# A change to a kernel

A Trainium2 kernel in raw Bass. Each change is traced through the code before it is run; then its result is given, and at the end why.

## The inputs

From the reference program:

~~~python
kernel_name = 'mk_macaron_d1_jaxref_r8_8a7b65'
~~~

The reference program's inputs, by name, type and shape:

~~~text
L0_attn_x: float32 [8, 512, 128]
L0_attn_miu_x: float32 [1, 1, 128]
L0_attn_lambda_: float32 [5, 1, 1, 128]
L0_attn_A_lora: float32 [128, 160]
L0_attn_B_lora: float32 [5, 32, 128]
L0_attn_td_miu: float32 [1, 1, 128]
L0_attn_td_A: float32 [128, 64]
L0_attn_td_B: float32 [64, 128]
L0_attn_u: float32 [2, 64]
L0_attn_Wr: float32 [128, 128]
L0_attn_Wk: float32 [128, 128]
L0_attn_Wv: float32 [128, 128]
L0_attn_Wg: float32 [128, 128]
L0_attn_Wo: float32 [128, 128]
L0_attn_gn_gamma: float32 [128]
L0_attn_gn_beta: float32 [128]
L0_ffn_ln1_w: float32 [128]
L0_ffn_ln1_b: float32 [128]
L0_ffn_w_qkv: float32 [128, 384]
L0_ffn_w_proj: float32 [128, 128]
L0_ffn_ln2_w: float32 [128]
L0_ffn_ln2_b: float32 [128]
L0_ffn_gate_w: float32 [128, 8]
L0_ffn_gate_b: float32 [8]
L0_ffn_w1: float32 [8, 128, 512]
L0_ffn_w2: float32 [8, 512, 128]
~~~

## The kernel

This version passes the check below. Parts that the changes do not touch are left out, as marked.

~~~python
from contextlib import ExitStack
import concourse.bass as bass
from concourse import mybir
F32 = mybir.dt.float32
BF16 = mybir.dt.bfloat16
I32 = mybir.dt.int32
ALU = mybir.AluOpType
ACT = mybir.ActivationFunctionType
AX_X = mybir.AxisListType.X
ds = bass.ds
P = 128
B, T = 8, 512
TOK = B * T
NT = TOK // P
# ... lines 15 to 25 left out
E, HID = 8, 512
HC = HID // P
SLOTS = TOK // P + E
EPS = 1e-5
RING = 4
SL = 8
ST = NT // SL
SW = ST * P
LATE = 24
def own(nc, name):
    return f"{name}_{nc.next_id()}"
class Phase(ExitStack):
    def __init__(self, nc):
        super().__init__()
        self.nc, self.semaphores = nc, []
    def semaphore(self, name):
        self.semaphores.append(self.nc.alloc_semaphore(own(self.nc, name)))
        return self.semaphores[-1]
# ... lines 44 to 49 left out
    for sem, value in waits:
        eng.wait_ge(sem, value)
    eng.sem_inc(passed, 1)
def pipeline(eng, count, stages, step, unroll=2):
# ... lines 54 to 61 left out
def after(eng, sem, j, back=0, per=1):
    if not isinstance(j, int) or j - back >= 0:
        eng.wait_ge(sem, (j - back + 1) * per)
def after_same_parity(eng, sem, j, i, back=0, per=16):
    if not isinstance(j, int) or j - back >= 0:
        eng.wait_ge(sem, (j - back - i) * (per // 2) + per)
class LayerNorm:
    def __init__(self, nc, ctx, name, tiles, eps, width=P, bufs=1):
        self.nc, self.tiles, self.eps, self.width, self.bufs = nc, tiles, eps, width, bufs
        def sb(what, shape, dt=F32):
            return ctx.enter_context(nc.sbuf_tensor(own(nc, f"{name}_{what}"), shape, dt))
        self.total, self.mean = sb("total", [P, tiles]), sb("mean", [P, tiles])
        self.square_sum, self.power = sb("square_sum", [P, tiles]), sb("power", [P, tiles])
        self.square = sb("square", [P, tiles, width])
        self.var, self.rstd = sb("var", [P, bufs, tiles]), sb("rstd", [P, bufs, tiles])
        self.centered = [sb(f"centered{i}", [P, tiles, width]) for i in range(bufs)]
        def sem(what):
            return ctx.semaphore(f"{name}_{what}")
# ... lines 80 to 82 left out
        self.var_ready, self.done = sem("var_ready"), sem("done")
    def wide(self, a):
        return a.unsqueeze(2).broadcast_to([P, self.tiles, self.width])
    def start(self, pool):
        self.nc.gpsimd.memset(self.power[:], -0.5).then_inc(self.done, 1)
    def center(self, vec, n, src, i=0):
# ... lines 89 to 96 left out
    def squares(self, act, n, i=0):
        act.wait_ge(self.is_centered, n + 1)
        self.nc.scalar.activation(self.square[:], self.centered[i][:], ACT.Square).then_inc(self.is_squared, 1)
    def variance(self, vec, n, i=0):
# ... lines 101 to 108 left out
    def power_(self, pool, n, i=0):
        pool.wait_ge(self.var_ready, n + 1)
        pool.wait_ge(self.done, n + 1)
        self.nc.gpsimd.tensor_tensor(self.rstd[:, i, :], self.var[:, i, :], self.power[:],
                                     ALU.pow).then_inc(self.pool_step, 1)
    def scale(self, pool, n, dst, i=0, *waits):
        self.power_(pool, n, i)
        wait_apart(pool, self.passed, (self.pool_step, n + 1), *waits)
        self.nc.gpsimd.tensor_tensor(dst, self.centered[i][:], self.wide(self.rstd[:, i, :]), ALU.mult).then_inc(self.done, 1)
    def scale_on_vector(self, vec, n, dst, i=0):
        vec.wait_ge(self.pool_step, n + 1)
        self.nc.vector.tensor_tensor(dst, self.centered[i][:], self.wide(self.rstd[:, i, :]), ALU.mult).then_inc(self.done, 1)
    def wait_done(self, eng, n):
        eng.wait_ge(self.done, n + 2)
    def done_free(self, eng, n):
        eng.wait_ge(self.done, n + 1)
def slices_of(x_dram):
    return x_dram.rearrange("b t c -> (b t) c").rearrange("(n p) c -> p n c", p=P)
def tiles_of(dram):
    return dram.rearrange("(n p) c -> p n c", p=P)
def load_constants(nc, ctx, d, x_all, padding, xs):
    s = {}
    def sb(name, shape, dt=F32):
        s[name] = ctx.enter_context(nc.sbuf_tensor(own(nc, name), shape, dt))
        return s[name]
    def column(name):
        return d["L0_ffn_" + name].rearrange("(c a) -> c a", a=1)
    first = [(sb("ident", [P, P]), d["ident"]), (sb("w_qkv", [P, 3 * P]), d["w_qkv"]),
             (sb("ln1_w", [P, 1]), column("ln1_w")), (sb("ln1_b", [P, 1]), column("ln1_b"))]
    rest = [(sb("w_proj", [P, P]), d["L0_ffn_w_proj"]),
            (sb("ln2_w", [P, 1]), column("ln2_w")), (sb("ln2_b", [P, 1]), column("ln2_b")),
            (sb("gate_w", [P, E]), d["L0_ffn_gate_w"]),
            (sb("gate_b", [P, E]), d["L0_ffn_gate_b"].rearrange("(a e) -> a e", a=1).broadcast_to([P, E])),
            (sb("below", [P, P]), d["below"]),
            (sb("counts", [P, SLOTS]), d["counts"]), (sb("restart", [P, E * NT]), d["restart"]),
            (sb("token", [P, NT]), d["token"])]
# ... lines 145 to 149 left out
    rest += [(sb("A_lora", [P, 5 * LORA]), d[a + "A_lora"]), (sb("td_A", [P, HS]), d[a + "td_A"]),
# ... lines 151 to 154 left out
             (sb("gn_w", [P, 1]), d[a + "gn_gamma"].rearrange("(c a) -> c a", a=1)),
             (sb("gn_b", [P, 1]), d[a + "gn_beta"].rearrange("(c a) -> c a", a=1)),
             (sb("level_masks", [P, DIAG_LEVELS + 1, BLOCK], I32), d["level_masks"])]
    sb("B_lora", [P, 4, P])
    sb("gn_w_half", [P, 1])
# ... lines 160 to 165 stand in the diff
    x_slices = slices_of(d["L0_attn_x"])
    def load_rest(sp):
        with sp.Fori(1, SL // 2) as pair:
            for i in range(2):
# ... lines 170 to 176 stand in the diff
        if part < E:
# ... lines 178 to 193 stand in the diff
            for dst, src in first:
                sp.dma_start(dst[:], src).then_inc(loaded, 16)
            for i in range(2):
                here = slice(i * ST, (i + 1) * ST)
                sp.dma_start(x_all[:, here, :], x_slices[:, here, :]).then_inc(s["x_loaded"][i], 16)
            sp.wait_ge(loaded, 16 * len(first))
            sp.wait_ge(zeros_set, 3)
        @block.vector
        def _(vec):
            vec.wait_ge(loaded, 16 * len(first))
            nc.vector.memset(s["ones"][:], 1.0).then_inc(cast, 1)
            vec.wait_ge(cast, 1)
# ... lines 206 to 213 stand in the diff
        def sb(name, shape, dt=F32):
            return ctx.enter_context(nc.sbuf_tensor(own(nc, name), shape, dt))
        sems = []
        def sem(name):
            x = ctx.semaphore(name)
            sems.append(x)
            return x
        def sbs(name, shape, dt=F32):
            return [sb(f"{name}{i}", shape, dt) for i in range(2)]
        def sem(name):
            return ctx.semaphore(name)
        lna = LayerNorm(nc, ctx, "lna", ST, EPS, bufs=2)
        lnb = LayerNorm(nc, ctx, "lnb", ST, EPS, bufs=2)
# ... lines 227 to 234 left out
        with nc.Block() as block:
            @block.sync
            def _(sp):
                def step(j, i, present):
                    o = 1 - i
                    if present(3):
                        for k, dram in (("q", qd), ("k", kd)):
                            after(sp, low[k], j, 3)
                            sp.dma_start(dram.rearrange("(c i) h t -> (i h) c t", i=DK)[:, :, ds((j - 3) * SW, SW)],
                                         parts[k][o][:].bitcast(F32)).then_inc(stored[k][o], 16)
# ... lines 245 to 247 left out
                for k in "qk":
                    for i in range(2):
                        sp.wait_ge(stored[k][i], 16 * SL // 2)
# ... lines 251 to 273 left out
            def _(act):
                a = nc.scalar
                def step(j, i, present):
# ... lines 277 to 286 left out
                    if present(2):
                        after(act, turned, j, 2)
                        after(act, made["v"], j, 4)
                        a.activation(hT[i][:], psT[i], ACT.Identity, bias=s["ln1_b"][:, 0:1],
                                     scale=s["ln1_w"][:, 0:1]).then_inc(h_ready, 1)
# ... lines 292 to 301 left out
                def step(j, i, present):
                    o = 1 - i
                    if present(0):
                        lna.scale(pool, j, z_all[:, ds(j * ST, ST), :], i)
                    if present(1):
                        free = [] if isinstance(j, int) and j < 3 else [(turned, j - 2)]
                        lnb.scale(pool, j - 1, zn[o][:], o, *free)
# ... lines 309 to 334 left out
def attention_phase(nc, ps, s, v_all, y_all, qd, kd, load=None):
    with Phase(nc) as ctx:
        def sb(name, shape, dt=F32):
            return ctx.enter_context(nc.sbuf_tensor(own(nc, name), shape, dt))
        def sem(name):
            return ctx.semaphore(name)
# ... lines 341 to 393 left out
        with nc.Block() as block:
# ... lines 395 to 587 left out
            def _(act):
# ... lines 589 to 599 left out
                def copy_o(count):
                    act.wait_ge(o_turned, count)
                    if not (isinstance(count, int) and count == 1):
                        act.wait_ge(o_done, count - 1)
                    a.activation(o_rows[:], ring("o").rearrange("p (q h w) -> p q h w", q=TPB, h=GROUP)[:, :, :, 0:DK + 1],
                                 ACT.Copy).then_inc(o_copied, 1)
                keep_rows(0, 1)
                def step(b, g, first, last):
                    G = NG * b + g
                    for u in range(TPB):
# ... lines 610 to 616 left out
                        for n, h in enumerate(E_ORDER):
# ... lines 618 to 620 left out
                            a.activation(probs[u % 2][:, h, :], ring("e", u, n), ACT.Exp,
                                         scale=float(DK) ** -0.5).then_inc(e_read, 1)
# ... lines 623 to 626 left out
            def _(vec):
# ... lines 628 to 631 left out
                def reduce_pair(i, u, pair, group):
                    vec.wait_ge(s_ready, 8 * group + 2 * u + pair + 1)
                    if u == 0 and pair == 0 and not (isinstance(group, int) and group < 2):
                        vec.wait_ge(split_done, group - 1)
                    v.tensor_reduce(maxima[i][:, :, pair, u:u + 1], psS[:, 2 * pair:2 * pair + 2, :], AX_X,
# ... lines 637 to 641 left out
                def step(b, g, first, last):
                    G = NG * b + g
                    ahead = not (last and g >= NG - 2)
                    for u in range(TPB):
                        if ahead:
# ... lines 647 to 653 stand in the diff
        def sem(name):
# ... lines 655 to 844 stand in the diff
        def sem(name):
            return ctx.semaphore(name)
        xT, hidT, w1_now = sb("xT", [P, P]), sb("hidT", [P, HC, P]), sb("w1_now", [P, HID])
        x_turned, xT_kept = sem("x_turned"), sem("xT_kept")
        first_done, hidT_kept, w1_staged = sem("first_done"), sem("hidT_kept"), sem("w1_staged")
        xt = [ctx.enter_context(nc.sbuf_tensor(own(nc, f"xt{i}"), [P, P + 1], F32)) for i in range(RING)]
        x_loaded = [sem(f"x_loaded{i}") for i in range(RING)]
        yt = [ctx.enter_context(nc.sbuf_tensor(own(nc, f"yt{i}"), [P, P], F32)) for i in range(RING)]
        number = [ctx.enter_context(nc.sbuf_tensor(own(nc, f"number{i}"), [P, 1], I32)) for i in range(RING)]
        passed, numbered = sem("passed"), sem("numbered")
        second_done, y_kept, y_stored = sem("second_done"), sem("y_kept"), [sem(f"y_stored{i}") for i in range(RING)]
        psX, psH, psY = ([ps[:, 2 * k + i, :] for i in range(2)] for k in range(3))
        with nc.Block() as block:
# ... lines 858 to 864 stand in the diff
                    for i in range(RING):
                        sp.wait_ge(x_turned, RING * (turn - 1) + i + 1)
                        sp.wait_ge(numbered, RING * (turn - 1) + i + 1)
                        load(RING * turn + i, i)
            @block.tensor
            def _(pe):
                t = nc.tensor
                def step(j, slot, present):
                    i = slot % 2
                    o = 1 - i
                    if present(2):
                        second_expert = pe.value_load(expert[0:1, ds(j - 2, 1)], min_val=0, max_val=E - 1)
                    if present(0):
                        pe.wait_ge(x_loaded[slot], (16 // RING) * (j - slot) + 16)
                        after(pe, xT_kept, j, 2)
                        t.transpose(psX[i][:, 0:P], xt[slot][:, 0:P], s["ident"][:]).then_inc(x_turned, 1)
# ... lines 881 to 897 left out
            def _(act):
                a = nc.scalar
                def step(j, i, present):
                    i %= 2
                    o = 1 - i
                    if present(0):
                        after(act, x_turned, j, 0)
                        after(act, first_done, j, 2)
                        a.activation(xT[i][:], psX[i][:, 0:P], ACT.Identity, bias=s["ln2_b"][:, 0:1],
                                     scale=s["ln2_w"][:, 0:1]).then_inc(xT_kept, 1)
                    if present(1):
                        after(act, first_done, j, 1)
                        after(act, second_done, j, 3)
                        a.activation(hidT[o][:].rearrange("p c t -> p (c t)"), psH[o], ACT.Gelu_apprx_tanh).then_inc(hidT_kept, 1)
# ... lines 912 to 946 left out
def combine_phase(nc, x_all, y_all, ys, out):
    with Phase(nc) as ctx:
        y_loaded = [ctx.semaphore(f"y_loaded{j}") for j in range(SL)]
        added, stored = ctx.semaphore("added"), ctx.semaphore("stored")
# ... lines 951 to 953 left out
            def _(sp):
                for j, here in enumerate(slices):
                    sp.dma_start(y_all[:, here, :], tiles_of(ys)[:, here, :]).then_inc(y_loaded[j], 16)
            @block.vector
            def _(vec):
                for j, here in enumerate(slices):
                    vec.wait_ge(y_loaded[j], 16)
                    nc.vector.scalar_tensor_tensor(x_all[:, here, :], y_all[:, here, :], 0.5, x_all[:, here, :],
                                                   ALU.mult, ALU.add).then_inc(added, 1)
            @block.scalar
            def _(act):
                for j, here in enumerate(slices):
                    act.wait_ge(added, j + 1)
                    act.dma_start(slices_of(out)[:, here, :], x_all[:, here, :]).then_inc(stored, 16)
                act.wait_ge(stored, 16 * SL)
def load_outputs(sp, y_all, ys, y_loaded):
    def step(j, i, present):
        here = ds(j * ST, ST)
        after_same_parity(sp, y_loaded[i], j, i, 2)
        sp.dma_start(y_all[:, here, :], tiles_of(ys)[:, here, :]).then_inc(y_loaded[i], 16)
    pipeline(sp, SL, 0, step)
class Signal:
    def __init__(self, nc, ctx, name, per=1):
        self.sem, self.per = ctx.semaphore(name), per
# ... lines 978 to 993 left out
        ln = LayerNorm(nc, ctx, "lnr", ST, EPS, bufs=2)
        normed = [ctx.enter_context(nc.sbuf_tensor(own(nc, f"r_normed{i}"), [P, ST, P], F32)) for i in range(2)]
        y_loaded = [ctx.semaphore(f"y_loaded{i}") for i in range(2)]
        added, turned, kept, zero = (ctx.semaphore(n) for n in ("added", "r_turned", "r_kept", "r_zero"))
        with nc.Block() as block:
            @block.sync
            def _(sp):
                load_outputs(sp, y_all, ys, y_loaded)
# ... lines 1002 to 1029 left out
            def _(pool):
                ln.start(pool)
                nc.gpsimd.memset(zT[:, :, 0:1], 0.0).then_inc(zero, 1)
                def step(j, i, present):
                    ln.power_(pool, j, i)
                pipeline(pool, SL, 0, step)
# ... lines 1036 to 1042 left out
                            last = nc.tensor.transpose(ps[:, i, q * P:(q + 1) * P], normed[i][:, q, :], s["ident"][:])
# ... lines 1044 to 1047 left out
        def sb(name, shape, dt=F32):
            return ctx.enter_context(nc.sbuf_tensor(own(nc, "r_" + name), shape, dt))
        def two(name, shape, dt=F32):
# ... lines 1051 to 1060 left out
        q0, k0, ru, v_rows, decay, gate = (two("q0", [P, T]), two("k0", [P, T]), two("ru", [P, T]),
                                           two("v_rows", [P, TPB, P]), two("decay", [P, T]), two("gate", [P, T]))
# ... lines 1063 to 1105 left out
        started, halved = ctx.semaphore("r_started"), ctx.semaphore("r_halved")
# ... lines 1107 to 1120 left out
            def _(vec):
                nc.vector.tensor_scalar(s["gn_w_half"][:], s["gn_w"][:], 0.5, None, ALU.mult).then_inc(halved, 1)
                nc.vector.tensor_scalar(s["gn_b_half"][:], s["gn_b"][:], 0.5, None, ALU.mult).then_inc(halved, 1)
                vec.wait_ge(halved, 2)
# ... lines 1125 to 1346 left out
                def project(b, bank, weights, f, made, rows=P):
                    mixed_ready.wait(pe, b, f + 1)
                    t.matmul(ps[0:rows, bank, :], weights, mixed[f][:], start=True, stop=True).then_inc(made.sem, 1)
# ... lines 1350 to 1478 left out
ORDER = (("scan", "start"), ("mix", "lora"), ("tail", "norm"), ("scan", "level1"), ("mix", "shift0"),
# ... lines 1480 to 1484 left out
def program(nc, d, out):
    with Phase(nc) as ctx:
        def sb(name, shape, dt=F32):
            return ctx.enter_context(nc.sbuf_tensor(own(nc, name), shape, dt))
        ps = ctx.enter_context(nc.psum_tensor("ps", [P, 8, 512], F32))
        x_all, z_all = sb("x_all", [P, NT, P]), sb("z_all", [P, NT, P])
        rows = sb("rows", [P, NT, P + 1])
# ... lines 1492 to 1516 stand in the diff
        'L0_attn_u', 'L0_attn_gn_gamma', 'L0_attn_gn_beta', 'L0_ffn_gate_w', 'L0_ffn_gate_b', 'L0_ffn_w1', 'L0_ffn_w2']
def kernel(**inputs):
    import numpy as _np
    import concourse.bacc as _bacc
# ... lines 1521 to 1524 left out
    def give(name, a):
        a = _np.ascontiguousarray(a)
        arrays[f"in_{name}"] = a
        d[name] = nc.dram_tensor(f"in_{name}", a.shape, _mybir.dt.from_np(a.dtype), kind="ExternalInput").ap()
# ... lines 1529 to 1539 left out
    give("counts", _np.tile(_np.arange(SLOTS, dtype=_np.float32), (P, 1)))
    give("token", _np.arange(TOK, dtype=_np.float32).reshape(NT, P).T)
    give("restart", _np.tile((_np.arange(E * NT) % NT != 0).astype(_np.float32), (P, 1)))
# ... lines 1543 to 1552 left out
~~~

## The check

Each version is built for the chip and then run in the instruction-level simulator with its race detector on. The run must end, and the outputs must be finite and agree with the reference within bounds. A version can fail by a data race, a semaphore race, a deadlock, NaN or inf, wrong values, a read of memory that it has not written, or a refusal by the build. The simulator fills memory that was never written with NaN and refuses most reads of bytes that still belong to an earlier tile. The race detector takes semaphore waits and drains, with what follows from them, as order. Queue order serves between TensorE's matmuls and transposes, except in the row-tile case below; on another engine it does not order a compute instruction's write after an earlier compute instruction's read, whatever the distance. It also counts as data races, when nothing orders them, two engines on one PSUM bank and 32-partition quadrant, reads included; two matmuls from different row tiles of one tiling mode into one bank and quadrant; and two Pool instructions in which different Q7 cores both read or both write the same 16 partitions, the cores being counted from each operand's start partition. A wait on an engine's compute instruction covers its earlier compute instructions. Most reads of SBUF or PSUM bytes last written under another tensor's name are refused, padding included.

## Change 1, to the kernel above

~~~diff
--- before.py
+++ after.py
@@ -160,6 +160,7 @@
     sb("gn_b_half", [P, 1])
     sb("ones", [P, P])
     loaded, rest_loaded = ctx.semaphore("constants_loaded"), ctx.semaphore("rest_loaded")
+    s["padding"] = padding
     s["x_loaded"] = [ctx.semaphore("x_loaded0"), ctx.semaphore("x_loaded1")]
     cast = ctx.semaphore("ident_cast")
     zeros_set, zeroed = ctx.semaphore("zeros_set"), ctx.semaphore("zeroed")
@@ -170,7 +171,6 @@
                 sp.wait_ge(s["x_loaded"][i], 16 * pair)
                 here = ds((2 * pair + i) * ST, ST)
                 sp.dma_start(x_all[:, here, :], x_slices[:, here, :]).then_inc(s["x_loaded"][i], 16)
-    padded = [(copy, i) for copy in xs for i in range(0, SLOTS, NT // 4)]
     def load_late(sp, part):
         for dst, src in rest[part::LATE]:
             sp.dma_start(dst[:], src).then_inc(rest_loaded, 16)
@@ -178,16 +178,15 @@
             sp.dma_start(s["w1"][:, part, :], d["L0_ffn_w1"][part]).then_inc(rest_loaded, 16)
             sp.dma_start(s["w2"][:, part, :, :],
                          d["L0_ffn_w2"][part].rearrange("(k c) d -> c k d", c=P)).then_inc(rest_loaded, 16)
-        elif part < E + len(padded):
-            copy, i = padded[part - E]
-            sp.dma_start(tiles_of(copy)[:, i:i + NT // 4, :], padding[:, 0:NT // 4, :]).then_inc(zeroed, 16)
-        elif part < E + len(padded) + 4:
-            f = part - E - len(padded)
+        elif part == E:
+            sp.dma_start(tiles_of(xs[E * (TOK + P):, :]), padding[:]).then_inc(zeroed, 16)
+        elif part <= E + 4:
+            f = part - E - 1
             at = slice(f * LORA, (f + 1) * LORA)
             sp.dma_start(s["B_lora"][at, f, :], d[a + "B_lora"][f]).then_inc(rest_loaded, 16)
     def wait_rest(sp):
         sp.wait_ge(rest_loaded, 16 * (len(rest) + 2 * E + 4))
-        sp.wait_ge(zeroed, 16 * len(padded))
+        sp.wait_ge(zeroed, 16)
     with nc.Block() as block:
         @block.sync
         def _(sp):
@@ -206,8 +205,8 @@
         @block.gpsimd
         def _(pool):
             nc.gpsimd.memset(s["B_lora"][:], 0.0).then_inc(zeros_set, 1)
-            nc.gpsimd.memset(padding[:, 0:NT // 4, 0:P], 0.0).then_inc(zeros_set, 1)
-            nc.gpsimd.memset(padding[:, 0:NT // 4, P:], float(TOK)).then_inc(zeros_set, 1)
+            nc.gpsimd.memset(padding[:, :, 0:P], 0.0).then_inc(zeros_set, 1)
+            nc.gpsimd.memset(padding[:, :, P:], float(TOK)).then_inc(zeros_set, 1)
     return s, load_rest, load_late, wait_rest
 def qkv_phase(nc, ps, s, x_all, z_all, v_all, qd, kd, load=None):
     with Phase(nc) as ctx:
@@ -647,7 +646,14 @@
                             for pair in range(PAIRS):
                                 reduce_pair(g % 2, u, pair, G + 2)
                 bodies(vec, step)
-def project_phase(nc, ps, s, x_all, z_all, y_all, logits):
+class Count:
+    def __init__(self, sem):
+        self.sem, self.n = sem, 0
+    def mark(self, ins):
+        self.n += 1
+        ins.then_inc(self.sem, 1)
+        return self.n
+def project_phase(nc, ps, s, x_all, z_all, rows, expert, first_row, xs):
     with Phase(nc) as ctx:
         def sb(name, shape, dt=F32):
             return ctx.enter_context(nc.sbuf_tensor(own(nc, name), shape, dt))
@@ -655,190 +661,272 @@
             return ctx.semaphore(name)
         def sbs(name, shape, dt=F32):
             return [sb(f"{name}{i}", shape, dt) for i in range(2)]
-        ln = LayerNorm(nc, ctx, "ln2", ST, EPS, bufs=2)
-        y_in, normed = sbs("y_in", [P, ST, P]), sbs("normed", [P, ST, P])
-        yT, h2T, x1 = sbs("yT", [P, SW]), sbs("h2T", [P, SW]), sb("x1", [P, ST, P])
-        y_loaded, norm_stored = [sem("y_loaded0"), sem("y_loaded1")], [sem("norm_stored0"), sem("norm_stored1")]
-        y_turned, y_kept, projected, x1_ready, halved = (
-            sem("y_turned"), sem("y_kept"), sem("projected"), sem("x1_ready"), sem("halved"))
-        h_turned, h_kept, gated, logits_kept = sem("h_turned"), sem("h_kept"), sem("gated"), sem("logits_kept")
+        yT, h2T = sbs("yT", [P, SW]), sbs("h2T", [P, SW])
+        x1 = [sb(f"x1{i}", [P, ST, P]) for i in range(3)]
+        stats, moments = sb("stats", [P, ST, 6]), sbs("moments", [P, ST, 2])
+        power, var, rstd = sb("power", [P, ST]), sbs("var", [P, ST]), sbs("rstd", [P, ST])
+        power_set, var_ready, rstd_ready = sem("power_set"), sem("var_ready"), sem("rstd_ready")
+        index, base = sb("index", [P, E]), sb("base", [P, E])
+        logit, best, equal = sb("logit", [P, ST, E]), sb("best", [P, ST]), sb("equal", [P, ST, E])
+        one_hot, place, run = sbs("one_hot", [P, ST + 1, E]), sb("place", [P, ST, E]), sbs("run", [P, E])
+        slot_f, slot = sb("slot_f", [P, ST]), sb("slot", [P, NT], I32)
+        total, above, tiles, ends, delta = (sb("total", [P, E]), sb("above", [P, E, NT]), sb("tiles", [P, E]),
+                                            sb("ends", [P, E]), sb("delta", [P, E]))
+        edge, over, crossed, row_f = sb("edge", [P, NT]), sb("over", [P, SLOTS, E]), sb("crossed", [P, SLOTS]), sb("row_f", [P, SLOTS])
+        pad_slot = sb("pad_slot", [P, E], I32)
+        numbered, y_turned, y_kept, projected = sem("numbered"), sem("y_turned"), sem("y_kept"), sem("projected")
+        x1_ready, halved, normed = sem("x1_ready"), sem("halved"), sem("normed")
+        h_turned, h_kept, gated, one_hot_ready = sem("h_turned"), sem("h_kept"), sem("gated"), sem("one_hot_ready")
+        ranked, placed, pads_ready, scattered = sem("ranked"), sem("placed"), sem("pads_ready"), sem("scattered")
+        vector_step = sem("vector_step")
         psY, psP, psH = ([ps[:, 2 * m + i, :] for i in range(2)] for m in range(3))
         psL = [ps[:, 6 + i, 0:ST * E] for i in range(2)]
+        psR = [ps[:, 6 + i, 2 * ST * E:(3 * ST + 1) * E] for i in range(2)]
+        c = s["counts"]
+        def tiles_in(j):
+            return slice(j * ST, (j + 1) * ST)
         with nc.Block() as block:
-            @block.sync
-            def _(sp):
-                def step(j, i, present):
-                    o = 1 - i
-                    if present(0):
-                        after(sp, y_turned, j, 2)
-                        sp.dma_start(y_in[i][:], y_all[:, ds(j * ST, ST), :]).then_inc(y_loaded[i], 16)
-                    if present(2):
-                        ln.wait_done(sp, j - 2)
-                        sp.dma_start(y_all[:, ds((j - 2) * ST, ST), :], normed[i][:]).then_inc(norm_stored[i], 16)
-                pipeline(sp, SL, 2, step)
-                for i in range(2):
-                    sp.wait_ge(norm_stored[i], 16 * SL // 2)
             @block.tensor
             def _(pe):
                 t = nc.tensor
-                def step(j, i, present):
-                    o = 1 - i
-                    if present(1):
-                        after(pe, y_kept, j, 1)
-                        after(pe, x1_ready, j, 3)
-                        for q in range(ST):
-                            last = t.matmul(psP[o][:, q * P:(q + 1) * P], yT[o][:, q * P:(q + 1) * P], s["w_proj"][:],
-                                            start=True, stop=True)
-                        last.then_inc(projected, 1)
-                    if present(0):
-                        after_same_parity(pe, y_loaded[i], j, i)
-                        after(pe, y_kept, j, 2)
-                        for q in range(ST):
-                            last = t.transpose(psY[i][:, q * P:(q + 1) * P], y_in[i][:, q, :], s["ident"][:])
-                        last.then_inc(y_turned, 1)
-                    if present(3):
-                        after(pe, h_kept, j, 3)
-                        after(pe, logits_kept, j, 5)
-                        for q in range(ST):
-                            last = t.matmul(psL[o][:, q * E:(q + 1) * E], h2T[o][:, q * P:(q + 1) * P], s["gate_w"][:],
-                                            start=True, stop=True)
-                        last.then_inc(gated, 1)
-                    if present(2):
-                        ln.wait_done(pe, j - 2)
-                        after(pe, h_kept, j, 4)
-                        for q in range(ST):
-                            last = t.transpose(psH[i][:, q * P:(q + 1) * P], normed[i][:, q, :], s["ident"][:])
-                        last.then_inc(h_turned, 1)
-                pipeline(pe, SL, 3, step)
+                def project(j):
+                    pe.wait_ge(y_kept, j + 1)
+                    if j >= 2:
+                        pe.wait_ge(x1_ready, j - 1)
+                    for q in range(ST):
+                        last = t.matmul(psP[j % 2][:, q * P:(q + 1) * P], yT[j % 2][:, q * P:(q + 1) * P], s["w_proj"][:],
+                                        start=True, stop=True)
+                    last.then_inc(projected, 1)
+                def turn_y(j):
+                    if j >= 2:
+                        pe.wait_ge(y_kept, j - 1)
+                    for q in range(ST):
+                        last = t.transpose(psY[j % 2][:, q * P:(q + 1) * P], rows[:, j * ST + q, 0:P], s["ident"][:])
+                    last.then_inc(y_turned, 1)
+                def gate(j):
+                    pe.wait_ge(h_kept, j + 1)
+                    if j >= 2:
+                        pe.wait_ge(placed, j - 1)
+                    for q in range(ST):
+                        last = t.matmul(psL[j % 2][:, q * E:(q + 1) * E], h2T[j % 2][:, q * P:(q + 1) * P], s["gate_w"][:],
+                                        start=True, stop=True)
+                    last.then_inc(gated, 1)
+                def turn_h(j):
+                    pe.wait_ge(normed, j + 1)
+                    if j >= 2:
+                        pe.wait_ge(h_kept, j - 1)
+                    for q in range(ST):
+                        last = t.transpose(psH[j % 2][:, q * P:(q + 1) * P], rows[:, j * ST + q, 0:P], s["ident"][:])
+                    last.then_inc(h_turned, 1)
+                def rank(j):
+                    hot = one_hot[j % 2][:].rearrange("p t e -> p (t e)")
+                    pe.wait_ge(one_hot_ready, j + 1)
+                    t.matmul(psR[j % 2], s["below"][:], hot, start=True, stop=False)
+                    for back in range(1, ST + 1):
+                        last = t.matmul(psR[j % 2][:, back * E:], s["ones"][:], hot[:, 0:(ST + 1 - back) * E],
+                                        start=False, stop=(back == ST))
+                    last.then_inc(ranked, 1)
+                for k in range(SL + 5):
+                    if 1 <= k <= SL:
+                        project(k - 1)
+                    if k < SL:
+                        turn_y(k)
+                    if 4 <= k < SL + 4:
+                        gate(k - 4)
+                    if 3 <= k < SL + 3:
+                        turn_h(k - 3)
+                    if 5 <= k:
+                        rank(k - 5)
             @block.scalar
             def _(act):
                 a = nc.scalar
-                def step(j, i, present):
-                    o = 1 - i
-                    if present(0):
-                        after(act, y_turned, j)
-                        after(act, projected, j, 2)
-                        a.activation(yT[i][:], psY[i], ACT.Copy).then_inc(y_kept, 1)
-                    if present(1):
-                        ln.squares(act, j - 1, o)
-                    if present(2):
-                        after(act, h_turned, j, 2)
-                        after(act, gated, j, 4)
-                        a.activation(h2T[i][:], psH[i], ACT.Identity, bias=s["ln2_b"][:, 0:1],
+                a.activation(rows[:, :, P:], s["token"][:].unsqueeze(2), ACT.Copy).then_inc(numbered, 1)
+                for k in range(SL + 3):
+                    if k < SL:
+                        act.wait_ge(y_turned, k + 1)
+                        if k >= 2:
+                            act.wait_ge(projected, k - 1)
+                        a.activation(yT[k % 2][:], psY[k % 2], ACT.Copy).then_inc(y_kept, 1)
+                    if k >= 3:
+                        j = k - 3
+                        act.wait_ge(h_turned, j + 1)
+                        if j >= 2:
+                            act.wait_ge(gated, j - 1)
+                        a.activation(h2T[j % 2][:], psH[j % 2], ACT.Identity, bias=s["ln2_b"][:, 0:1],
                                      scale=s["ln2_w"][:, 0:1]).then_inc(h_kept, 1)
-                pipeline(act, SL, 2, step)
             @block.vector
             def _(vec):
                 v = nc.vector
-                def step(j, i, present):
-                    o = 1 - i
-                    if present(1):
-                        here = ds((j - 1) * ST, ST)
-                        after(vec, projected, j, 1)
-                        after(vec, halved, j, 2)
-                        v.tensor_tensor(x1[:], z_all[:, here, :], psP[o].rearrange("p (t c) -> p t c", c=P),
-                                        ALU.add).then_inc(x1_ready, 1)
-                        after(vec, x1_ready, j, 1)
-                        ln.center(vec, j - 1, x1[:], o)
-                        v.scalar_tensor_tensor(x_all[:, here, :], x1[:], 0.5, x_all[:, here, :], ALU.mult,
-                                               ALU.add).then_inc(halved, 1)
-                    if present(3):
-                        after(vec, gated, j, 3)
-                        v.tensor_tensor(logits[:, ds((j - 3) * ST, ST), :], psL[o].rearrange("p (t e) -> p t e", e=E),
-                                        s["gate_b"][:].unsqueeze(1).broadcast_to([P, ST, E]),
-                                        ALU.add).then_inc(logits_kept, 1)
-                    if present(1):
-                        ln.variance(vec, j - 1, o)
-                pipeline(vec, SL, 3, step)
-                vec.wait_ge(logits_kept, SL)
-                vec.wait_ge(halved, SL)
+                steps = Count(vector_step)
+                def wide(a):
+                    return a.unsqueeze(2).broadcast_to([P, ST, E])
+                indices = index[:].unsqueeze(1).broadcast_to([P, ST, E])
+                steps.mark(v.tensor_scalar(index[:], c[:, 0:E], float(E), None, ALU.subtract))
+                steps.mark(v.tensor_scalar(base[:], c[:, 0:E], float(TOK + P), None, ALU.mult))
+                for i in range(2):
+                    steps.mark(v.memset(one_hot[i][:, ST:, :], 0.0))
+                ready = steps.mark(v.tensor_scalar(edge[:], c[:, 0:NT], float(P), None, ALU.mult))
+                vec.wait_ge(vector_step, ready)
+                run_at = [steps.mark(v.tensor_copy(run[0][:], base[:]))]
+                def add(j):
+                    vec.wait_ge(projected, j + 1)
+                    if j >= 3:
+                        vec.wait_ge(halved, j - 2)
+                        vec.wait_ge(normed, j - 2)
+                    v.tensor_tensor(x1[j % 3][:], z_all[:, tiles_in(j), :], psP[j % 2].rearrange("p (t c) -> p t c", c=P),
+                                    ALU.add).then_inc(x1_ready, 1)
+                def halve(j):
+                    v.scalar_tensor_tensor(x_all[:, tiles_in(j), :], x1[j % 3][:], 0.5, x_all[:, tiles_in(j), :],
+                                           ALU.mult, ALU.add).then_inc(halved, 1)
+                def moments_of(j):
+                    vec.wait_ge(x1_ready, j + 1)
+                    for q in range(ST):
+                        done = steps.mark(v.bn_stats(stats[:, q, :], x1[j % 3][:, q, :]))
+                    return done
+                def gather_moments(j, done):
+                    if j >= 2:
+                        vec.wait_ge(normed, j - 1)
+                    for q in range(ST):
+                        vec.wait_ge(vector_step, done - ST + 1 + q)
+                        last = steps.mark(v.bn_aggr(moments[j % 2][:, q, :], stats[:, q, :]))
+                    return last
+                def variance(j, done):
+                    vec.wait_ge(vector_step, done)
+                    if j >= 2:
+                        vec.wait_ge(rstd_ready, j - 1)
+                    v.tensor_scalar(var[j % 2][:], moments[j % 2][:, :, 1], EPS, None, ALU.add).then_inc(var_ready, 1)
+                def norm(j):
+                    vec.wait_ge(rstd_ready, j + 1)
+                    vec.wait_ge(y_turned, j + 1)
+                    for q in range(ST):
+                        last = v.tensor_scalar(rows[:, j * ST + q, 0:P], x1[j % 3][:, q, :], moments[j % 2][:, q, 0:1],
+                                               rstd[j % 2][:, q:q + 1],
+                                               ALU.subtract, ALU.mult)
+                    last.then_inc(normed, 1)
+                def logits(j):
+                    vec.wait_ge(gated, j + 1)
+                    return steps.mark(v.tensor_tensor(logit[:], psL[j % 2].rearrange("p (t e) -> p t e", e=E),
+                                                      s["gate_b"][:].unsqueeze(1).broadcast_to([P, ST, E]), ALU.add))
+                def greatest(done):
+                    vec.wait_ge(vector_step, done)
+                    return steps.mark(v.tensor_reduce(best[:], logit[:], AX_X, ALU.max))
+                def equals(done):
+                    vec.wait_ge(vector_step, done)
+                    return steps.mark(v.tensor_tensor(equal[:], logit[:], wide(best[:]), ALU.is_equal))
+                def numbers(done):
+                    vec.wait_ge(vector_step, done)
+                    return steps.mark(v.tensor_tensor(equal[:], equal[:], indices, ALU.mult))
+                def first(done):
+                    vec.wait_ge(vector_step, done)
+                    return steps.mark(v.tensor_reduce(best[:], equal[:], AX_X, ALU.min))
+                def choose(j, done):
+                    vec.wait_ge(vector_step, done)
+                    if j >= 2:
+                        vec.wait_ge(ranked, j - 1)
+                    v.tensor_tensor(one_hot[j % 2][:, 0:ST, :], indices, wide(best[:]), ALU.is_equal).then_inc(one_hot_ready, 1)
+                def places(j):
+                    vec.wait_ge(ranked, j + 1)
+                    vec.wait_ge(vector_step, run_at[0])
+                    r = psR[j % 2]
+                    added = steps.mark(v.tensor_tensor(place[:], r[:, 0:ST * E].rearrange("p (t e) -> p t e", e=E),
+                                                       run[j % 2][:].unsqueeze(1).broadcast_to([P, ST, E]), ALU.add))
+                    run_at[0] = steps.mark(v.tensor_tensor(run[1 - j % 2][:], run[j % 2][:], r[:, ST * E:], ALU.add))
+                    return added
+                def own_places(j, done):
+                    vec.wait_ge(vector_step, done)
+                    return steps.mark(v.tensor_tensor(place[:], place[:], one_hot[j % 2][:, 0:ST, :], ALU.mult))
+                def slots(j, done):
+                    vec.wait_ge(vector_step, done)
+                    return steps.mark(v.tensor_reduce(slot_f[:], place[:], AX_X, ALU.add))
+                def whole(j, done):
+                    vec.wait_ge(vector_step, done)
+                    v.tensor_copy(slot[:, tiles_in(j)], slot_f[:]).then_inc(placed, 1)
+                for k in range(1, SL + 6):
+                    a, n, l, p = k - 1, k - 2, k - 4, k - 6
+                    adds, norms, picks, puts = a < SL, 0 <= n < SL, 0 <= l < SL, 0 <= p
+                    if adds:
+                        add(a)
+                    if puts:
+                        put = places(p)
+                    if picks:
+                        pick = logits(l)
+                    if adds:
+                        moment = moments_of(a)
+                    if picks:
+                        pick = greatest(pick)
+                    if puts:
+                        put = own_places(p, put)
+                    if adds:
+                        moment = gather_moments(a, moment)
+                    if picks:
+                        pick = equals(pick)
+                    if puts:
+                        put = slots(p, put)
+                    if adds:
+                        variance(a, moment)
+                        halve(a)
+                    if picks:
+                        pick = numbers(pick)
+                    if puts:
+                        whole(p, put)
+                    if norms:
+                        norm(n)
+                    if picks:
+                        pick = first(pick)
+                        choose(l, pick)
+                counted = run[SL % 2]
+                vec.wait_ge(vector_step, run_at[0])
+                v.tensor_scalar(pad_slot[:], counted[:], s["token"][:, 0:1], None, ALU.add).then_inc(pads_ready, 1)
+                done = steps.mark(v.tensor_tensor(total[:], counted[:], base[:], ALU.subtract))
+                vec.wait_ge(vector_step, done)
+                done = steps.mark(v.tensor_tensor(above[:], total[:].unsqueeze(2).broadcast_to([P, E, NT]),
+                                                  edge[:].unsqueeze(1).broadcast_to([P, E, NT]), ALU.is_gt))
+                vec.wait_ge(vector_step, done)
+                done = steps.mark(v.tensor_reduce(tiles[:], above[:], AX_X, ALU.add))
+                vec.wait_ge(vector_step, done)
+                steps.mark(v.tensor_scalar(delta[:], tiles[:], -float(P), float(TOK + P), ALU.mult, ALU.add))
+                done = steps.mark(v.tensor_tensor_scan(ends[:], s["ones"][:, 0:E], tiles[:], 0.0, ALU.mult, ALU.add))
+                vec.wait_ge(vector_step, done)
+                done = steps.mark(v.tensor_tensor(over[:], c[:, 0:SLOTS].unsqueeze(2).broadcast_to([P, SLOTS, E]),
+                                                  ends[:].unsqueeze(1).broadcast_to([P, SLOTS, E]), ALU.is_ge))
+                vec.wait_ge(vector_step, done)
+                done = steps.mark(v.tensor_reduce(crossed[:], over[:], AX_X, ALU.add))
+                vec.wait_ge(vector_step, done)
+                last = steps.mark(v.tensor_scalar(expert[:], crossed[:], float(E - 1), None, ALU.min))
+                done = steps.mark(v.tensor_tensor(over[:], over[:], delta[:].unsqueeze(1).broadcast_to([P, SLOTS, E]), ALU.mult))
+                vec.wait_ge(vector_step, done)
+                done = steps.mark(v.tensor_reduce(row_f[:], over[:], AX_X, ALU.add))
+                vec.wait_ge(vector_step, done)
+                done = steps.mark(v.scalar_tensor_tensor(first_row[:], c[:, 0:SLOTS], float(P), row_f[:], ALU.mult, ALU.add))
+                vec.wait_ge(vector_step, done)
             @block.gpsimd
             def _(pool):
-                def step(j, i, present):
-                    o = 1 - i
-                    if present(1):
-                        free = [] if isinstance(j, int) and j < 3 else [(norm_stored[o], 8 * (j - 1 - o)), (h_turned, j - 2)]
-                        ln.scale(pool, j - 1, normed[o][:], o, *free)
-                ln.start(pool)
-                pipeline(pool, SL, 1, step)
-def route_phase(nc, ps, s, rows, logits, slot, expert, xs):
-    with Phase(nc) as ctx:
-        def sb(name, shape, dt=F32):
-            return ctx.enter_context(nc.sbuf_tensor(own(nc, name), shape, dt))
-        def sem(name):
-            return ctx.semaphore(name)
-        best, first = sb("best", [P, NT]), sb("first", [P, NT])
-        equal, one_hot = sb("equal", [P, NT, E]), sb("one_hot", [P, NT, E])
-        tile_count, running = sb("tile_count", [P, E, NT]), sb("running", [P, E, NT])
-        tiles, tiles_end, base = sb("tiles", [P, E]), sb("tiles_end", [P, E]), sb("base", [P, E])
-        place, slot_f, over = sb("place", [P, NT, E]), sb("slot_f", [P, NT]), sb("over", [P, SLOTS, E])
-        expert_f = sb("expert_f", [P, SLOTS])
-        step, one_hot_ready, ranked, slots_ready, scattered, numbered = (
-            sem("step"), sem("one_hot_ready"), sem("ranked"), sem("slots_ready"), sem("scattered"), sem("numbered"))
-        rank = ps[:, 0, 0:NT * E]
-        count = ps[:, 0, NT * E:2 * NT * E]
-        c = s["counts"]
-        with nc.Block() as block:
-            @block.vector
-            def _(vec):
-                v = nc.vector
-                v.tensor_copy(rows[:, :, P:], s["token"][:].unsqueeze(2)).then_inc(numbered, 1)
-                done = [0]
-                def link(ins):
-                    done[0] += 1
-                    ins.then_inc(step, 1)
-                    vec.wait_ge(step, done[0])
-                experts = c[:, 0:E].unsqueeze(1)
-                link(v.tensor_reduce(best[:], logits[:], AX_X, ALU.max))
-                link(v.tensor_tensor(equal[:], logits[:], best[:].unsqueeze(2).broadcast_to([P, NT, E]), ALU.is_equal))
-                link(v.tensor_scalar(over[:, 0, :], c[:, 0:E], float(E), None, ALU.subtract))
-                link(v.tensor_tensor(equal[:], equal[:], over[:, 0:1, :].broadcast_to([P, NT, E]), ALU.mult))
-                link(v.tensor_reduce(first[:], equal[:], AX_X, ALU.min))
-                link(v.tensor_tensor(one_hot[:], over[:, 0:1, :].broadcast_to([P, NT, E]),
-                                     first[:].unsqueeze(2).broadcast_to([P, NT, E]), ALU.is_equal))
-                link(v.tensor_copy(base[:], c[:, 0:E]))
-                v.tensor_copy(slot_f[:], first[:]).then_inc(one_hot_ready, 1)
-                vec.wait_ge(ranked, 1)
-                link(v.tensor_copy(tile_count[:], count.rearrange("p (t e) -> p e t", e=E)))
-                link(v.tensor_tensor_scan(running[:].rearrange("p e t -> p (e t)"), s["restart"][:],
-                                          tile_count[:].rearrange("p e t -> p (e t)"), 0.0, ALU.mult, ALU.add))
-                link(v.tensor_scalar(place[:, :, 0], c[:, 0:NT], float(P), None, ALU.mult))
-                total = running[:, :, NT - 1]
-                above = equal[:].rearrange("p t e -> p (t e)").rearrange("p (e t) -> p e t", e=E)
-                link(v.tensor_tensor(above, total.unsqueeze(2).broadcast_to([P, E, NT]),
-                                     place[:, :, 0].unsqueeze(1).broadcast_to([P, E, NT]), ALU.is_gt))
-                link(v.tensor_reduce(tiles[:], above, AX_X, ALU.add))
-                link(v.tensor_tensor_scan(tiles_end[:], s["ones"][:, 0:E], tiles[:], 0.0, ALU.mult, ALU.add))
-                link(v.tensor_tensor(base[:], tiles_end[:], tiles[:], ALU.subtract))
-                link(v.tensor_tensor(running[:], running[:], tile_count[:], ALU.subtract))
-                link(v.tensor_tensor(place[:], running[:].rearrange("p e t -> p t e"),
-                                     rank.rearrange("p (t e) -> p t e", e=E), ALU.add))
-                link(v.tensor_scalar(base[:], base[:], float(P), None, ALU.mult))
-                link(v.tensor_tensor(place[:], place[:], base[:].unsqueeze(1).broadcast_to([P, NT, E]), ALU.add))
-                link(v.tensor_tensor(place[:], place[:], one_hot[:], ALU.mult))
-                link(v.tensor_reduce(slot_f[:], place[:], AX_X, ALU.add))
-                link(v.tensor_copy(slot[:], slot_f[:]))
-                link(v.tensor_tensor(over[:], c[:, 0:SLOTS].unsqueeze(2).broadcast_to([P, SLOTS, E]),
-                                     tiles_end[:].unsqueeze(1).broadcast_to([P, SLOTS, E]), ALU.is_ge))
-                link(v.tensor_reduce(expert_f[:], over[:], AX_X, ALU.add))
-                link(v.tensor_scalar(expert_f[:], expert_f[:], float(E - 1), None, ALU.min))
-                v.tensor_copy(expert[:], expert_f[:]).then_inc(slots_ready, 1)
-            @block.tensor
-            def _(pe):
-                t = nc.tensor
-                hot = one_hot[:].rearrange("p t e -> p (t e)")
-                pe.wait_ge(one_hot_ready, 1)
-                t.matmul(rank, s["below"][:], hot, start=True, stop=True)
-                t.matmul(count, s["ones"][:], hot, start=True, stop=True).then_inc(ranked, 1)
-            @block.gpsimd
-            def _(pool):
-                pool.wait_ge(slots_ready, 1)
+                g = nc.gpsimd
+                def scatter(j):
+                    pool.wait_ge(normed, j + 1)
+                    pool.wait_ge(placed, j + 1)
+                    for i in range(j * ST, (j + 1) * ST):
+                        pool.indirect_dma_start(xs, bass.IndirectOffsetOnAxis(ap=slot[:, i:i + 1], axis=0),
+                                                rows[:, i, :], None).then_inc(scattered, 16)
+                def scale(j):
+                    pool.wait_ge(var_ready, j + 1)
+                    if j >= 2:
+                        pool.wait_ge(normed, j - 1)
+                    g.tensor_tensor(rstd[j % 2][:], var[j % 2][:], power[:], ALU.pow).then_inc(rstd_ready, 1)
+                g.memset(power[:], -0.5).then_inc(power_set, 1)
+                pool.wait_ge(power_set, 1)
                 pool.wait_ge(numbered, 1)
-                for i in range(NT):
-                    pool.indirect_dma_start(xs, bass.IndirectOffsetOnAxis(ap=slot[:, i:i + 1], axis=0),
-                                            rows[:, i, :], None).then_inc(scattered, 16)
-                pool.wait_ge(scattered, 16 * NT)
-def expert_phase(nc, ps, s, expert, xs, ys):
+                for k in range(1, SL + 7):
+                    if k <= SL:
+                        scale(k - 1)
+                    if k >= 7:
+                        scatter(k - 7)
+                pool.wait_ge(pads_ready, 1)
+                for e in range(E):
+                    pool.indirect_dma_start(xs, bass.IndirectOffsetOnAxis(ap=pad_slot[:, e:e + 1], axis=0),
+                                            s["padding"][:, 0, :], None).then_inc(scattered, 16)
+                pool.wait_ge(scattered, 16 * (NT + E))
+def expert_phase(nc, ps, s, expert, first_row, xs, ys):
     with Phase(nc) as ctx:
         def sb(name, shape, dt=F32):
             return [ctx.enter_context(nc.sbuf_tensor(own(nc, f"{name}{i}"), shape, dt)) for i in range(2)]
@@ -858,7 +946,8 @@
             @block.sync
             def _(sp):
                 def load(j, i):
-                    sp.dma_start(xt[i][:], xs[ds(j * P, P), :]).then_inc(x_loaded[i], 16)
+                    row = sp.value_load(first_row[0:1, ds(j, 1)], min_val=0, max_val=E * (TOK + P) + (SLOTS - NT - 1) * P)
+                    sp.dma_start(xt[i][:], xs[ds(row, P), :]).then_inc(x_loaded[i], 16)
                 for j in range(RING):
                     load(j, j)
                 with sp.Fori(1, SLOTS // RING) as turn:
@@ -1492,25 +1581,24 @@
         y_all = rows[:, :, 0:P]
         qd = nc.dram_tensor("q_split", (SPLITS * DK, H, TOK), F32, kind="Internal").ap()
         kd = nc.dram_tensor("k_split", (SPLITS * DK, H, TOK), F32, kind="Internal").ap()
-        xs = [nc.dram_tensor(f"sorted{i}", (SLOTS * P, P + 1), F32, kind="Internal").ap() for i in range(2)]
+        xs = nc.dram_tensor("sorted", (E * (TOK + P) + (SLOTS - NT) * P, P + 1), F32, kind="Internal").ap()
         ys = nc.dram_tensor("expert_out", (TOK, P), F32, kind="Internal").ap()
-        padding = sb("padding", [P, NT // 4, P + 1])
+        padding = sb("padding", [P, SLOTS - NT, P + 1])
         s, *load = load_constants(nc, ctx, d, x_all, padding, xs)
-        logits, slot, expert = sb("logits", [P, NT, E]), sb("slot", [P, NT], I32), sb("expert", [P, SLOTS], I32)
-        def ffn(copy, load=None):
+        expert, first_row = sb("expert", [P, SLOTS], I32), sb("first_row", [P, SLOTS], I32)
+        def ffn(load=None):
             with ExitStack() as inner:
                 v_all = inner.enter_context(nc.sbuf_tensor(own(nc, "v_all"), [P, NT, H, DK + 1], F32))
                 qkv_phase(nc, ps, s, x_all, z_all, v_all, qd, kd, load)
                 attention_phase(nc, ps, s, v_all, y_all, qd, kd, load)
-            project_phase(nc, ps, s, x_all, z_all, y_all, logits)
-            route_phase(nc, ps, s, rows, logits, slot, expert, xs[copy])
-            expert_phase(nc, ps, s, expert, xs[copy], ys)
-        ffn(0, load)
+            project_phase(nc, ps, s, x_all, z_all, rows, expert, first_row, xs)
+            expert_phase(nc, ps, s, expert, first_row, xs, ys)
+        ffn(load)
         with ExitStack() as inner:
             zT = inner.enter_context(nc.sbuf_tensor("zT", [P, B, T + 1], F32))
             turn_phase(nc, ps, s, x_all, y_all, ys, zT)
             recurrence_phase(nc, ps, s, x_all, zT)
-        ffn(1)
+        ffn()
         combine_phase(nc, x_all, y_all, ys, out)
 _INS = ['L0_attn_x', 'L0_ffn_w_proj', 'L0_ffn_ln1_w', 'L0_ffn_ln1_b', 'L0_ffn_ln2_w', 'L0_ffn_ln2_b',
         'L0_attn_miu_x', 'L0_attn_A_lora', 'L0_attn_B_lora', 'L0_attn_td_miu', 'L0_attn_td_A', 'L0_attn_td_B',
~~~

### Trace

1. The diff, hunk by hunk.
 - load_constants: adds `s["padding"]`. One DMA of `padding[:]` into `xs[E * (TOK + P):, :]` replaces the `padded` list, and the `zeroed` target becomes 16. The B_lora parts move to E+1..E+4, and two memsets cover all of `padding`.
 - `Count`: a Python counter that increments a semaphore by 1.
 - project_phase: rewritten and merged with route_phase. Buffers include x1 (3), stats, moments (2), var/rstd (2), one_hot (2), place, run (2), slot, pad_slot. PSUM banks are 0-1 psY, 2-3 psP, 4-5 psH, and 6-7 shared by psL (columns 0:32) and psR (64:104). Semaphores include gated, placed, ranked, one_hot_ready, vector_step and scattered.
 - expert_phase: `load` takes its row from `first_row`.
 - program: one `xs` of 8*4224+1024 = 34816 rows; padding [P, 8, 129]; `expert` and `first_row` are int32.

2. Padding. SLOTS = 32+8 = 40, so SLOTS-NT = 8 = NT//4 and the buffer keeps its size. The tail is 1024 rows, which `tiles_of` makes [128, 8, 129], matching `padding[:]`. The three memsets on `zeros_set` are met by `sp.wait_ge(zeros_set, 3)`. Parts 0..7 load w1/w2, 8 is padding and 9..12 are B_lora with f = 0..3. One `zeroed` increment of 16 meets the wait of 16. This closes.

3. Routing arithmetic: does every row that is read get written? `base` = 4224e, and `run` ends as base + count in run[SL % 2] = run[0], since places(7) writes run[1-1]. `token[:, 0]` is p, so the pads cover count..count+127 of each expert. A region holds 4224 = 4096+128 rows. A last partial tile reaches at most count+127. For slot j of expert e, `first_row` = 128j + sum of delta over the finished experts = base_e + 128(j - start_e). Past the last used tile it is 33792 + 128(j - total), and with total >= 32 the largest is 33792+896, exactly `max_val`; the 128 rows end at 34816. This closes.

4. psR: ST = 4, so the output is 40 columns and `hot` is 5*8 = 40. For back = 1..4, output and input both have 40-8*back columns. The first matmul writes all 40 with start=True; the rest accumulate with no other matmul between them on PE. The PSUM page states that a start clears the whole bank's bits, so could a gate's start cut the group? The group is contiguous in queue order and psL results are already complete data, so no. The zero fifth block of `one_hot` is memset before choose(0), whose increment rank(0) awaits. This closes.

5. Bank 6+i between PE and VectorE. logits(j) reads before choose(j), through the vector_step chain; rank(j) waits `one_hot_ready` j+1. places(j) reads before whole(j); gate(j+2) waits `placed` j+1. The accesses are ordered both ways. The same waits must now be followed for progress, in step 8.

6. LayerNorm data. add(j) waits `halved` and `normed` at j-2, meaning x1 of j-3 is free, and the normed wait covers the earlier bn_stats. stats is rewritten by moments_of(j) after variance(j-1) waited for the last bn_aggr. moments[j%2] is rewritten after `normed` j-1; var after `rstd_ready` j-1; rstd after `normed` j-1. norm(j) overwrites rows after `y_turned` j+1, and turn_h(j) reads after `normed` j+1. The subtractions and products use [P,1] fp32 scalars in SBUF, legal on VectorE. These close.

7. Early trips, as the machine runs them.
 - PE k=0: turn_y(0). k=1: project(0), turn_y(1). k=2: project(1), turn_y(2). k=3: project(2) needs `x1_ready` 1, given by add(0) in vector k=1; then turn_y(3) and turn_h(0), which needs norm(0), in vector k=2.
 - PE k=4: project(3), turn_y(4), gate(0) with no `placed` wait, turn_h(1). Vector k=4 then runs logits(0) and ends with choose(0), so `one_hot_ready` = 1.
 - PE k=5: project(4), turn_y(5), gate(1) with no `placed` wait, turn_h(2), which needs norm(2) from vector k=4, then rank(0), so `ranked` = 1. Vector k=5 runs add(4), logits(1) with `gated` = 2, norm(3), choose(1).

8. Middle trip k=6: can VectorE reach whole(0) before it needs gate(2)?
 - PE k=6: project(5), turn_y(6), then gate(2). `if j >= 2: pe.wait_ge(placed, j - 1)` gives `placed` >= 1. Only after this does its `last.then_inc(gated, 1)` bring `gated` to 3.
 - Vector k=6: a=5, n=4, l=2, p=0. The order is add(5), places(0) (`ranked` 1, met), then `pick = logits(l)`, which begins with `vec.wait_ge(gated, j + 1)`, that is `gated` >= 3.
 - `placed` is incremented only in `whole`: `v.tensor_copy(slot[:, tiles_in(j)], slot_f[:]).then_inc(placed, 1)`. whole(0) is called at k=6 under `if puts: whole(p, put)`, after logits, greatest, own_places, equals, slots, variance, halve and numbers. At k=5, p = -1 and `puts` is false, so no earlier increment exists.

9. Can anything else release it? `gated` is incremented only by gate, and gates 0 and 1 give 2. VectorE waits in its own stream for `gated` 3, PE waits for `placed` 1, and the increment of `placed` stands behind VectorE's wait. Both streams are in order and the wait holds everything after it. No printed increment on another engine raises either semaphore. The cycle is gate(2) -> whole(0) -> logits(2) -> gate(2), on every schedule.

10. Remaining places, briefly. Pool at k=7 would wait in scatter(0) for `placed` 1 and so stalls too, but is not part of the cycle. ACT stalls on later turns. The pad scatters, the scan and the expert phase are never reached. The token and pad scatters name disjoint rows, so no race would be met there first. The new buffers are together smaller than the removed LayerNorm, y_in and normed buffers, so space gives no refusal.

11. Weighing. The storage and index arithmetic hold, and ordering for data is complete up to the stall. The one fault is certain: the psL/psR bank guard asks for tile 0's placement before tile 2's logits, while VectorE issues tile 2's logits before finishing tile 0's placement. The forecast is a hang in the first project phase, at k=6, with PE on `placed` >= 1 and VectorE on `gated` >= 3.

Verdict before the run: it deadlocks (chance of passing: 3 in 100).

### Result

The version deadlocked.

~~~text
DeadlockException: Deadlock detected!
simulate(): machine quiescent with 28 timeline(s) still parked — deadlock:
  core 0 I-4639: parked on SemWait { wait: SyncWait { sync_type: semaphore, id: 122, ant_name: Some("placed_4531"), wait_mode: sem_ge_imm, wait_value: Some(1), wait_reg: None }, receive_overhead_ns: 29 }
  core 0 I-4792: parked on SemWait { wait: SyncWait { sync_type: semaphore, id: 117, ant_name: Some("h_turned_4526"), wait_mode: sem_ge_imm, wait_value: Some(4), wait_reg: None }, receive_overhead_ns: 4 }
  core 0 I-4975: parked on SemWait { wait: SyncWait { sync_type: semaphore, id: 119, ant_name: Some("gated_4528"), wait_mode: sem_ge_imm, wait_value: Some(3), wait_reg: None }, receive_overhead_ns: 7 }
[cut]
~~~

## Trying a fix

Steps 8 and 9 found this fault: I-4639 waits for `placed_4531` at 1 in gate(2), and I-4975 for `gated_4528` at 3 in logits(2). The repair must signal the last `psR` read in `places`, which precedes logits(2); a separate semaphore keeps the interleaving.

~~~diff
--- before.py
+++ after.py
@@ -679,5 +679,5 @@
         h_turned, h_kept, gated, one_hot_ready = sem("h_turned"), sem("h_kept"), sem("gated"), sem("one_hot_ready")
         ranked, placed, pads_ready, scattered = sem("ranked"), sem("placed"), sem("pads_ready"), sem("scattered")
-        vector_step = sem("vector_step")
+        vector_step, taken = sem("vector_step"), sem("taken")
         psY, psP, psH = ([ps[:, 2 * m + i, :] for i in range(2)] for m in range(3))
         psL = [ps[:, 6 + i, 0:ST * E] for i in range(2)]
@@ -707,5 +707,5 @@
                     pe.wait_ge(h_kept, j + 1)
                     if j >= 2:
-                        pe.wait_ge(placed, j - 1)
+                        pe.wait_ge(taken, j - 1)
                     for q in range(ST):
                         last = t.matmul(psL[j % 2][:, q * E:(q + 1) * E], h2T[j % 2][:, q * P:(q + 1) * P], s["gate_w"][:],
@@ -828,8 +828,10 @@
                     vec.wait_ge(ranked, j + 1)
                     vec.wait_ge(vector_step, run_at[0])
+                    if j >= 1:
+                        vec.wait_ge(taken, j)
                     r = psR[j % 2]
                     added = steps.mark(v.tensor_tensor(place[:], r[:, 0:ST * E].rearrange("p (t e) -> p t e", e=E),
                                                        run[j % 2][:].unsqueeze(1).broadcast_to([P, ST, E]), ALU.add))
-                    run_at[0] = steps.mark(v.tensor_tensor(run[1 - j % 2][:], run[j % 2][:], r[:, ST * E:], ALU.add))
+                    v.tensor_tensor(run[1 - j % 2][:], run[j % 2][:], r[:, ST * E:], ALU.add).then_inc(taken, 1)
                     return added
                 def own_places(j, done):
@@ -876,5 +878,5 @@
                         choose(l, pick)
                 counted = run[SL % 2]
-                vec.wait_ge(vector_step, run_at[0])
+                vec.wait_ge(taken, SL)
                 v.tensor_scalar(pad_slot[:], counted[:], s["token"][:, 0:1], None, ALU.add).then_inc(pads_ready, 1)
                 done = steps.mark(v.tensor_tensor(total[:], counted[:], base[:], ALU.subtract))
~~~

places(j-2) now raises `taken` to j-1 before logits(j), so gate(j) can proceed, while both `psR` reads and the earlier `psL` read remain ordered before its write. The running totals wait on `taken`, ending at 8. One semaphore is added, and the `vector_step` counts shift consistently. The main risk is a fault after trip 6 that the stall hid, in the scatters or the expert loads; the recounted waits show no second cycle. Chance of passing: 83 in 100.

The patched version passed the check.

The pass confirms that the deadlock is gone and that the forecast's risk after trip 6 did not materialize; the patched version was not run on a chip. It cures the fault and keeps the trip-6 interleaving. "The repair must signal the last `psR` read" is too strong: moving `whole(0)`, with the `own_places(0)` and `slots(0)` that it needs, ahead of logits(2) would also break the cycle (not run). The retained `run_at[0]` wait serves only `places(0)`. No printed line shows another place to mend.

## Why change 1 failed

The order of the calls in the code decides it: a wait holds its own stream, so an increment behind it cannot release it. Before the change, the gate waited for `logits_kept`, which the PSUM read of the logits itself raised, and the ranks used PSUM in a later phase. A chip would hang too, since the Trainium skill's page "Debugging Trainium Hangs" lists unsatisfiable semaphore waits as a cause.

The trace in hindsight. Step 8 decided it, and step 9 closed the cycle.

Step 10 is false where it says "Pool at k=7 would wait in scatter(0) for `placed` 1". Pool stops one trip sooner. At k=6 it runs scale(5), which waits for `var_ready` >= 6. VectorE stops in logits(2) before variance(5), leaving `var_ready` at 5.

The 33792+896 of step 3, as `max_val`, and the 40 psR columns of step 4 recount correctly. Step 10 dismissed space without a sum. The deadlock settled the cycle. The patched version leaves the row arithmetic and the psR accumulation group untouched, so its pass supports steps 3 and 4, and it shows that space gives no refusal.

To carry over. When a software-pipelined loop guards a shared PSUM bank with a semaphore incremented late in a consumer's trip, write out the first trip where the guard applies and check that the increment precedes, in the consumer's own stream, its wait on the guarded producer. An increment on the last read that the guard protects is the earliest safe one; one on a later compute instruction of the same engine serves too if it still stands before that wait.
